# A change to a kernel

A Trainium2 kernel in raw Bass. Each change is traced through the code before it is run; then its result is given, and at the end why.

## The inputs

From the reference program:

~~~python
kernel_name = 'mk_decoder_preln_d1_seqx_r8_2ffd64'
~~~

The reference program's inputs, by name, type and shape:

~~~text
x: float32 [8, 256, 128]
ctx_1024: float32 [8, 512, 128]
L0_attn_Wq: float32 [128, 128]
L0_attn_Wk: float32 [128, 128]
L0_attn_Wv: float32 [128, 128]
L0_attn_bias_table: float32 [255, 16]
L0_attn_ln_gamma: float32 [128]
L0_attn_ln_beta: float32 [128]
L0_xattn_ln_m_g: float32 [128]
L0_xattn_ln_m_b: float32 [128]
L0_xattn_ln_l_g: float32 [128]
L0_xattn_ln_l_b: float32 [128]
L0_xattn_Wq: float32 [128, 1024]
L0_xattn_Wkv: float32 [128, 2048]
L0_xattn_Wout: float32 [1024, 128]
L0_ffn_Wg: float32 [8, 128]
L0_ffn_W1: float32 [8, 128, 512]
L0_ffn_W2: float32 [8, 256, 128]
~~~

## The kernel

This version passes the check below. Parts that the changes do not touch are left out, as marked.

~~~python
from contextlib import ExitStack
import concourse.bass as bass
import concourse.mybir as mybir
from concourse.alu_op_type import AluOpType as ALU
F32 = mybir.dt.float32
F32R = mybir.dt.float32r
U32 = mybir.dt.uint32
ACT = mybir.ActivationFunctionType
AX = mybir.AxisListType
P = 128
B, S, E = 8, 256, 128
C = 512
H = 16
D_SELF = E // H
D_CROSS = 64
EPS = 1e-5
QT = S // P
NT = B * QT
KC = C // P
L = C + S
KT = L // P
HALF = L // 2
PAIRS = H // 2
G = H // 4
N_EXP, TOP, I_FF = 8, 2, 256
N_TOK = B * S
CAP = int(N_TOK * TOP * 1.25 / N_EXP)
def wait(engine, sem, value):
# ... lines 29 to 35 stand in the diff
            return es.enter_context(nc.sbuf_tensor(name, shape, dt))
        def sem(name):
            return es.enter_context(nc.semaphore(name))
        x_all = sb("x_all", [P, NT, E])
        o_all = sb("o_all", [P, NT, E])
        xnT_all = sb("xnT_all", [P, N_TOK])
        ident = sb("ident", [P, P])
# ... lines 43 to 46 left out
        score = es.enter_context(nc.psum_tensor("score", [P, 2, 1024], F32))
        tr_a = es.enter_context(nc.psum_tensor("tr_a", [P, 512], F32))
        tr_b = es.enter_context(nc.psum_tensor("tr_b", [P, 512], F32))
        av = es.enter_context(nc.psum_tensor("av", [P, 512], F32))
        misc = es.enter_context(nc.psum_tensor("misc", [P, 512], F32))
        with ExitStack() as attentions:
# ... lines 53 to 66 stand in the diff
            rsum = at("rsum", [P, 4, 4])
            rinv = at("rinv", [P, 4, 4])
            probs = at("probs", [P, 4, 4 * S])
            probsT = at("probsT", [P, 2, 2 * KT * S])
            avT = at("avT", [P, 2, S])
            prepare(nc, es, sb, sem, locals())
            self_attention(nc, sb, sem, locals())
            latents(nc, sb, sem, locals())
# ... lines 75 to 83 stand in the diff
        ctx_sb = v["probs"][:].rearrange("p u (t e) -> p (u t) e", e=E)
        xn = v["o_all"]
        kv_full = tmp("kv_full", [P, 2, C])
# ... lines 87 to 127 stand in the diff
                pool.wait_ge(rstd_ready, 2 * k + 1)
                pool.tensor_tensor(rstd[:, 0:n, :], rstd[:, 0:n, :], half_neg[:, 0:n, :], ALU.pow).then_inc(rstd_ready, 1)
        @block.vector
        def _(dve):
            count = [0]
            def link(ins, hold):
                count[0] += 1
                ins.then_inc(vec, 1)
# ... lines 136 to 145 stand in the diff
            for t in range(NT):
                last = dve.bn_aggr(mv[:, t, :], stats[:, t, :])
                if t < NT - 1:
                    link(last, False)
            last.then_inc(var_ready, 1)
            dve.wait_ge(rstd_ready, 2)
# ... lines 152 to 157 stand in the diff
            for t in range(B * KC):
                last = dve.bn_aggr(mv[:, t, :], stats[:, t, :])
                if t < B * KC - 1:
                    link(last, False)
            last.then_inc(var_ready, 1)
            dve.wait_ge(rstd_ready, 4)
            for t in range(B * KC):
                dve.tensor_scalar(ctx_sb[:, t, :], ctx_sb[:, t, :], mv[:, t, 0:1], rstd[:, t, :],
                                  ALU.subtract, ALU.mult).then_inc(ctx_normed, 1)
# ... lines 167 to 177 stand in the diff
        @block.tensor
        def _(pe):
            pe.wait_ge(wc_loaded, 32)
            for h in range(H):
                r = slice(64 * (h % 2), 64 * (h % 2) + 64)
                at = (h % 2) * 512 + (h // 2) % 4 * P
# ... lines 184 to 186 left out
            pe.wait_ge(consts, 4)
            for k in range(NT // 4):
                if k >= 2:
                    pe.wait_ge(xt_free, k - 1)
                pe.wait_ge(x_normed, 4 * k + 4)
# ... lines 192 to 197 stand in the diff
                    pe.wait_ge(tr_free, b - 1)
                pe.wait_ge(ctx_normed, KC * (b + 1))
                for k in range(KC):
                    m = pe.transpose(bank[:, k * P:(k + 1) * P], ctx_sb[:, b * KC + k, :], ident[:])
                m.then_inc(tr_done, 1)
        @block.scalar
        def _(act):
            act.dma_start(wq_c_sb[:], v["wq_c"]).then_inc(wc_loaded, 16)
# ... lines 206 to 216 stand in the diff
                act.wait_ge(mt_done, k + 1)
                act.activation(mt_all[:, 0, 8 * k:8 * k + 8, :].rearrange("p (h o) e -> p o h e", o=2),
                               score[:, k, :].rearrange("p (o h e) -> p o h e", o=2, e=E), ACT.Copy,
                               scale=D_CROSS ** -0.5).then_inc(mt_hi, 1)
# ... lines 221 to 227 stand in the diff
                act.wait_ge(tr_done, b + 1)
                if b >= 2:
                    act.wait_ge(kv_lo, b - 1)
                act.activation(kv_full[:, b % 2, :], bank[:], ACT.Identity, scale=gb_cols[:, 0:1],
                               bias=gb_cols[:, 1:2]).then_inc(tr_free, 1)
# ... lines 233 to 285 stand in the diff
                        at = half * 512 + k * P
                        m = pe.transpose(bank[:, k * P:(k + 1) * P], probs[:, u % 4, at:at + P], ident[:])
                    m.then_inc(tr_done, 1)
            def attend(b, g):
                n = G * b + g
# ... lines 291 to 372 stand in the diff
                act.wait_ge(tr_done, 2 * n + 1)
                wait(act, av_done, G * b + g - 1)
                act.activation(probsT[:, g % 2, 0:4 * S].rearrange("p (k q) -> p k q", k=4)[:, :, qt * P:(qt + 1) * P],
# ... lines 376 to 441 stand in the diff
                dve.wait_ge(qk_done, U * b + u + 1)
                dve.tensor_reduce(nmax[:, u % 4, :], score[:, u % 2, :].rearrange("p (j k) -> p j k", j=4),
                                  axis=AX.X, op=ALU.max, negate=True).then_inc(max_done, 1)
            def evacuate_b(b, u):
                n, g, qt = U * b + u, u // QT, u % QT
                dve.wait_ge(tr_done, 2 * n + 2)
# ... lines 448 to 507 stand in the diff
    step(m)
    for t in range(n):
        m = dve.bn_aggr(mv[:, t, :], stats[:, t, :])
    m.then_inc(ready, 1)
def latents(nc, sb, sem, v):
    x_all, o_all, kvT, ident, gb_rows, gb_cols = (v[k] for k in ("x_all", "o_all", "kvT", "ident", "gb_rows", "gb_cols"))
    stats, mv, rstd, half_neg = (v[k] for k in ("stats", "mv", "rstd", "half_neg"))
    banks = (v["misc"], v["av"])
    with ExitStack() as own:
        full = own.enter_context(nc.sbuf_tensor("full", [P, NT // 4, 512], F32))
        step_done, var_ready, rstd_ready, latent_ready, tr_done, tr_free, hi_ready = (
            sem("l_" + n) for n in ("step_done", "var_ready", "rstd_ready", "latent_ready", "tr_done", "tr_free", "hi_ready"))
# ... lines 520 to 578 left out
    x_all, kvT, ident, mt_all, wv_all, wo_all = (v[k] for k in ("x_all", "kvT", "ident", "mt_all", "wv_all", "wo_all"))
    score, tr_a, tr_b, av, misc = (v[k] for k in ("score", "tr_a", "tr_b", "av", "misc"))
    nmax, rsum, rinv, probs, probsT, avT = (v[k] for k in ("nmax", "rsum", "rinv", "probs", "probsT", "avT"))
    IT = B * PAIRS // 2
    ITB = PAIRS // 2
    U = 4
    HI_LO = ((0, 0), (0, 1), (1, 0))
    with ExitStack() as own:
        def tmp(name, shape, dt=F32):
            return own.enter_context(nc.sbuf_tensor(name, shape, dt))
# ... lines 589 to 592 left out
        qk_done, max_done, exp_done, inv_done, p_ready = (sem("c_" + n) for n in ("qk_done", "max_done", "exp_done", "inv_done", "p_ready"))
        tr_done, ta_free, tb_free, av_done, avT_ready = (sem("c_" + n) for n in ("tr_done", "ta_free", "tb_free", "av_done", "avT_ready"))
        misc_full, misc_free, out_added, q_split = (sem("c_" + n) for n in ("misc_full", "misc_free", "out_added", "q_split"))
        weights_staged, tokens_staged, norm_called = (sem("c_" + n) for n in ("weights_staged", "tokens_staged", "norm_called"))
        block = own.enter_context(nc.Block())
        OUT0, Q1, V01, V23, OUT1, V45, Q2 = range(7)
        VALUES = (V01, V23, V45)
        R = 7
        def use(i, k):
            if isinstance(i, int) and i == 0:
                return 1 + (Q1, V01, V23, V45, Q2).index(k)
            return R * i + k - 1
# ... lines 605 to 625 left out
            def transposes(p, u):
                n = U * p + u
                pe.wait_ge(p_ready, n + 1)
                for half, bank, free in ((0, tr_a, ta_free), (1, tr_b, tb_free)):
                    wait(pe, free, n)
                    for k in range(KT // 2):
                        at = half * HALF + k * P
                        m = pe.transpose(bank[:, k * P:(k + 1) * P], probs[:, u % 4, at:at + P], ident[:])
                    m.then_inc(tr_done, 1)
# ... lines 635 to 720 left out
            def exponentials(p, u):
                n = U * p + u
                act.wait_ge(max_done, n + 1)
                if not isinstance(n, int) or n >= 4:
                    act.wait_ge(tr_done, 2 * n - 6)
                act.activation(probs[:, u, 0:L].rearrange("p (a k) -> p a k", a=2),
                               score[:, u % 2, :].rearrange("p (a k) -> p a k", a=2)[:, :, 0:HALF], ACT.Exp,
                               bias=nmax[:, u, 0:1], accum_out=rsum[:, u, 0:1]).then_inc(exp_done, 1)
            def evacuate_a(p, par, u):
                n, h, qt = U * p + u, u // 2, u % 2
                act.wait_ge(tr_done, 2 * n + 1)
                wait(act, av_done, p - 1)
                act.activation(probsT[:, par, KT * h * S:(KT * h + 3) * S].rearrange("p (k q) -> p k q", k=3)[:, :, qt * P:(qt + 1) * P],
                               tr_a[:, 0:HALF].rearrange("p (k q) -> p k q", k=3), ACT.Copy).then_inc(ta_free, 1)
            def evacuate_av(p, par):
                act.wait_ge(av_done, p + 1)
                wait(act, out_added, p - 1)
                act.activation(avT[:, par, :], av[:, 0:S], ACT.Copy).then_inc(avT_ready, 1)
# ... lines 739 to 794 left out
            def maxima(p, u):
                dve.wait_ge(qk_done, U * p + u + 1)
                dve.tensor_reduce(nmax[:, u, 0:1], score[:, u % 2, :].rearrange("p (a k) -> p a k", a=2)[:, :, 0:HALF],
                                  axis=AX.XY, op=ALU.max, negate=True).then_inc(max_done, 1)
            def evacuate_b(p, par, u):
                n, h, qt = U * p + u, u // 2, u % 2
                dve.wait_ge(tr_done, 2 * n + 2)
                wait(dve, av_done, p - 1)
                dve.tensor_copy(probsT[:, par, (KT * h + 3) * S:(KT * h + 6) * S].rearrange("p (k q) -> p k q", k=3)[:, :, qt * P:(qt + 1) * P],
                                tr_b[:, 0:HALF].rearrange("p (k q) -> p k q", k=3)).then_inc(tb_free, 1)
# ... lines 805 to 813 left out
            def add_output(i, n, at):
                dve.wait_ge(misc_full, at + 1)
                wait(dve, out_added, n)
                x = x_all[:, bass.ds((i // ITB) * QT, QT), :]
                dve.tensor_tensor(x, misc[:, 0:S].rearrange("p (t e) -> p t e", t=QT), x, ALU.add).then_inc(out_added, 1)
# ... lines 819 to 860 left out
            def batch(b, first=False):
                if not first:
                    pool.wait_ge(misc_full, use(ITB * b - 1, V45) + 1)
                pool.dma_start(kv[:], kvT[:, :, bass.ds(b, 1), :].rearrange("p a o l -> p a (o l)")).then_inc(tokens_staged, 16)
                for p in range(PAIRS):
                    for u in range(U):
                        divide(PAIRS * b + p, u)
# ... lines 868 to 870 left out
def experts(nc, sb, sem, v):
    x_all, o_all, xnT_all, ident = (v[k] for k in ("x_all", "o_all", "xnT_all", "ident"))
    stats, mv, rstd, half_neg = (v[k] for k in ("stats", "mv", "rstd", "half_neg"))
    misc, av, tr_a, tr_b, score = (v[k] for k in ("misc", "av", "tr_a", "tr_b", "score"))
    TT = N_TOK // 512
    with ExitStack() as own:
        def tmp(name, shape, dt=F32):
            return own.enter_context(nc.sbuf_tensor(name, shape, dt))
# ... lines 879 to 881 left out
        xnT = tmp("xnT_parts", [P, 2, N_TOK], F32R)
        w2_sb = tmp("w2_sb", [P, 2, 2, E])
        hid = tmp("hid", [P, 2, 2, 512])
        before = tmp("before", [P, P])
# ... lines 886 to 899 left out
        step_done, var_ready, rstd_ready, normed, tr_done, tr_free = (
            sem("e_" + n) for n in ("step_done", "var_ready", "rstd_ready", "normed", "tr_done", "tr_free"))
        consts, w1_hi, w1_lo, x_hi, x_lo, logits_done, chosen_ready, places_done, gap_ready, gate_exp, wg_loaded, w_loaded = (
            sem("e_" + n) for n in ("consts", "w1_hi", "w1_lo", "x_hi", "x_lo", "logits_done", "chosen_ready", "places_done", "gap_ready", "gate_exp", "wg_loaded", "w_loaded"))
# ... lines 904 to 1067 left out
        def _(act):
# ... lines 1069 to 1072 left out
            for k in range(NT // 4):
                act.wait_ge(tr_done, k + 1)
                act.activation(xnT_all[:, 512 * k:512 * k + 512], (tr_a, tr_b)[k % 2][:], ACT.Copy).then_inc(tr_free, 1)
            for k in range(NT // 4):
                act.wait_ge(tr_free, k + 1)
                act.activation(xnT[:, 0, 512 * k:512 * k + 512], xnT_all[:, 512 * k:512 * k + 512], ACT.Copy).then_inc(x_hi, 1)
# ... lines 1079 to 1081 left out
            def gelu(n, tt):
                for f in range(2):
                    act.wait_ge(up_done, 2 * n + f + 1)
                    wait(act, down_done, n - 1)
                    act.activation(hid[:, tt % 2, f, :], score[:, f, 0:512], ACT.Gelu).then_inc(gelu_done, 1)
# ... lines 1087 to 1091 left out
_INS = {
    "x_in": lambda a: a["x"].reshape(B * S, E),
    "ctx_in": lambda a: a["ctx_1024"].reshape(B * C, E),
# ... lines 1095 to 1101 stand in the diff
    "wo_c": lambda a: a["L0_xattn_Wout"].reshape(PAIRS, P, E).transpose(1, 0, 2),
    "wg": lambda a: a["L0_ffn_Wg"].T,
    "w1": lambda a: a["L0_ffn_W1"],
    "w2": lambda a: a["L0_ffn_W2"],
}
def kernel(**inputs):
    import numpy as np
    import concourse.bacc as bacc
    from concourse.bass_utils import run_bass_kernel_spmd
    a = {k: np.asarray(x) for k, x in inputs.items()}
# ... lines 1112 to 1117 stand in the diff
    build(nc, out=out, **aps)
    r = run_bass_kernel_spmd(nc, [arrays], core_ids=[0])
    return r.results[0]["out"].reshape(B, S, E)
~~~

## The check

Each version is built for the chip and then run in the instruction-level simulator with its race detector on. The run must end, and the outputs must be finite and agree with the reference within bounds. A version can fail by a data race, a semaphore race, a deadlock, NaN or inf, wrong values, a read of memory that it has not written, or a refusal by the build. The simulator fills memory that was never written with NaN and refuses most reads of bytes that still belong to an earlier tile.

## Change 1, to the kernel above

~~~diff
--- before.py
+++ after.py
@@ -29,7 +29,7 @@
     if isinstance(value, int) and value <= 0:
         return
     engine.wait_ge(sem, value)
-def build(nc, x_in, ctx_in, wq_s, wk_s, wv_s, line_in, ln_rows, ln_cols, wq_c, wk_c, wv_c, wo_c, wg, w1, w2, out):
+def build(nc, x_in, ctx_in, wq_s, wk_s, wv_s, line_in, row_masks, ln_rows, ln_cols, wq_c, wk_c, wv_c, wo_c, wg, w1, w2, out):
     es = ExitStack()
     with es:
         def sb(name, shape, dt=F32):
@@ -53,14 +53,13 @@
             def at(name, shape, dt=F32):
                 return attentions.enter_context(nc.sbuf_tensor(name, shape, dt))
             kvT = at("kvT", [P, 2, B, L], F32R)
-            bias = at("bias", [P, QT, H, S])
             mt_all = at("mt_all", [P, 2, H, E], F32R)
             wv_all = at("wv_all", [P, 2, H * D_CROSS], F32R)
             wo_all = at("wo_all", [P, PAIRS, E])
-            wq_sb = at("wq_sb", [P, E])
-            wk_sb = at("wk_sb", [P, E])
-            wv_sb = at("wv_sb", [P, 4 * P])
-            head_mask = at("head_mask", [P, H])
+            wq_stack = at("wq_stack", [P, G, P])
+            wk_stack = at("wk_stack", [P, G, P])
+            v_all = at("v_all", [P, NT, E])
+            masks = at("masks", [P, 8])
             gb_rows = at("gb_rows", [P, 2, E])
             gb_cols = at("gb_cols", [P, 4])
             nmax = at("nmax", [P, 4, 4])
@@ -75,9 +74,9 @@
             cross_attention(nc, sb, sem, locals())
         experts(nc, sb, sem, locals())
 def prepare(nc, es, sb, sem, v):
-    x_all, kvT, bias, mt_all, ident, misc, score = (v[k] for k in ("x_all", "kvT", "bias", "mt_all", "ident", "misc", "score"))
+    x_all, kvT, mt_all, ident, misc, score = (v[k] for k in ("x_all", "kvT", "mt_all", "ident", "misc", "score"))
     stats, mv, rstd, half_neg, xnT_all = (v[k] for k in ("stats", "mv", "rstd", "half_neg", "xnT_all"))
-    head_mask, gb_cols, gb_rows = v["head_mask"], v["gb_cols"], v["gb_rows"]
+    gb_cols, gb_rows = v["gb_cols"], v["gb_rows"]
     with ExitStack() as own:
         def tmp(name, shape):
             return own.enter_context(nc.sbuf_tensor(name, shape, F32))
@@ -87,41 +86,46 @@
         wv_full = tmp("wv_full", [P, H * D_CROSS])
         wq_c_sb = tmp("wq_c_sb", [P, PAIRS, E])
         wk_c_sb = tmp("wk_c_sb", [P, PAIRS, E])
+        wq_sb = tmp("wq_sb", [P, E])
+        wk_sb = tmp("wk_sb", [P, E])
+        wv_sb = tmp("wv_sb", [P, E])
+        mirror = tmp("mirror", [P, P])
+        v_rev = tmp("v_rev", [P, NT, E])
         line = tmp("line", [H, 2 * S])
-        line_dram = nc.dram_tensor("line_dram", (H, P, 2 * S), F32)
+        bias = v["probsT"][:].rearrange("p a (h k) -> p (a h) k", k=S + P)
+        line_dram = nc.dram_tensor("line_dram", (H, 2 * S), F32)
         x_loaded, ctx_loaded, wc_loaded, w_loaded = sem("x_loaded"), sem("ctx_loaded"), sem("wc_loaded"), sem("w_loaded")
-        line_loaded, line_made, line_stored, bias_loaded = sem("line_loaded"), sem("line_made"), sem("line_stored"), sem("bias_loaded")
+        line_loaded, line_made, line_stored, bias_loaded = sem("line_loaded"), sem("line_made"), sem("line_stored"), (sem("bias_a_loaded"), sem("bias_b_loaded"))
         consts, vec, var_ready, rstd_ready = sem("consts"), sem("p_vec"), sem("p_var_ready"), sem("p_rstd_ready")
-        mt_hi, wv_hi, kv_hi, kv_lo = sem("mt_hi"), sem("wv_hi"), sem("kv_hi"), sem("kv_lo")
-        x_normed, xt_done, xt_free, wv_cleared = sem("x_normed"), sem("xt_done"), sem("xt_free"), sem("wv_cleared")
+        mt_hi, mt_lo, wv_hi, kv_hi, kv_lo = sem("mt_hi"), sem("mt_lo"), sem("wv_hi"), sem("kv_hi"), sem("kv_lo")
+        x_normed, xt_done, xt_free, stacked = sem("x_normed"), sem("xt_done"), sem("xt_free"), sem("stacked")
+        v_done, v_free, rev_done, rev_free, shift_done = sem("v_done"), sem("v_free"), sem("rev_done"), sem("rev_free"), sem("shift_done")
         ctx_normed, mt_done, tr_done, tr_free = sem("ctx_normed"), sem("mt_done"), sem("p_tr_done"), sem("p_tr_free")
         block = own.enter_context(nc.Block())
         @block.sync
         def _(sp):
             sp.dma_start(x_all[:], v["x_in"].rearrange("(t p) e -> p t e", p=P)).then_inc(x_loaded, 16)
-            sp.dma_start(line[:, S:2 * S - 1], v["line_in"]).then_inc(line_loaded, 16)
+            sp.dma_start(line[:, 0:S - 1], v["line_in"]).then_inc(line_loaded, 16)
             sp.dma_start(ctx_sb[:], v["ctx_in"].rearrange("(t p) e -> p t e", p=P)).then_inc(ctx_loaded, 16)
-            sp.wait_ge(line_made, 2)
-            sp.dma_start(line_dram.ap(), line[:].rearrange("h (o k) -> h o k", o=1).to_broadcast([H, P, 2 * S])).then_inc(line_stored, 16)
+            sp.wait_ge(line_made, 1)
+            sp.dma_start(line_dram.ap(), line[:]).then_inc(line_stored, 16)
             sp.wait_ge(line_stored, 16)
-            for qt in range(QT):
-                window = bass.AP(line_dram, S - 1 - qt * P, [[2 * S - 1, P], [2 * S * P, H], [1, S]])
-                sp.dma_start(bias[:, qt], window).then_inc(bias_loaded, 16)
-            sp.wait_ge(bias_loaded, 16 * QT)
-            sp.wait_ge(w_loaded, 16 * 7)
+            for half in range(2):
+                window = bass.AP(line_dram, half * (H // 2) * 2 * S, [[1, P], [2 * S, H // 2], [1, S + P]])
+                sp.dma_start(bias[:, half * (H // 2):(half + 1) * (H // 2), :], window).then_inc(bias_loaded[half], 16)
+            for half in range(2):
+                sp.wait_ge(bias_loaded[half], 16)
+            sp.wait_ge(w_loaded, 16 * 8)
         @block.gpsimd
         def _(pool):
             pool.memset(ident[:], 0.0).then_inc(consts, 1)
-            pool.memset(head_mask[:], 1.0).then_inc(consts, 1)
+            pool.memset(mirror[:], 0.0).then_inc(consts, 1)
             pool.memset(half_neg[:], -0.5).then_inc(consts, 1)
             pool.wait_ge(consts, 3)
             pool.affine_select(out=ident[:], in_=ident[:], compare_op=ALU.not_equal, fill=1.0,
                                base=0, pattern=[[-1, P]], channel_multiplier=1).then_inc(consts, 1)
-            pool.affine_select(out=head_mask[:], in_=head_mask[:], compare_op=ALU.is_ge, fill=0.0,
-                               base=0, pattern=[[-D_SELF, H]], channel_multiplier=1).then_inc(consts, 1)
-            pool.wait_ge(consts, 5)
-            pool.affine_select(out=head_mask[:], in_=head_mask[:], compare_op=ALU.is_ge, fill=0.0,
-                               base=D_SELF - 1, pattern=[[D_SELF, H]], channel_multiplier=-1).then_inc(consts, 1)
+            pool.affine_select(out=mirror[:], in_=mirror[:], compare_op=ALU.not_equal, fill=1.0,
+                               base=1 - P, pattern=[[1, P]], channel_multiplier=1).then_inc(consts, 1)
             for k, n in enumerate((NT, B * KC)):
                 pool.wait_ge(var_ready, k + 1)
                 pool.tensor_scalar(rstd[:, 0:n, :], mv[:, 0:n, 1:2], EPS, 1.0, ALU.add, ALU.mult).then_inc(rstd_ready, 1)
@@ -136,10 +140,8 @@
                 if hold:
                     dve.wait_ge(vec, count[0])
                 return ins
-            dve.memset(v["wv_sb"][:], 0.0).then_inc(wv_cleared, 1)
             dve.wait_ge(line_loaded, 16)
-            dve.tensor_copy(line[:, 0:S], line[:, S:S + 1].to_broadcast([H, S])).then_inc(line_made, 1)
-            dve.memset(line[:, 2 * S - 1:2 * S], 0.0).then_inc(line_made, 1)
+            dve.tensor_copy(line[:, S - 1:2 * S], line[:, S - 2:S - 1].to_broadcast([H, S + 1])).then_inc(line_made, 1)
             dve.wait_ge(x_loaded, 16)
             for t in range(NT):
                 link(dve.bn_stats(stats[:, t, :], x_all[:, t, :]), t == NT - 1)
@@ -152,6 +154,14 @@
             for t in range(NT):
                 dve.tensor_scalar(xn[:, t, :], x_all[:, t, :], mv[:, t, 0:1], rstd[:, t, :],
                                   ALU.subtract, ALU.mult).then_inc(x_normed, 1)
+            dve.wait_ge(w_loaded, 16 * 8)
+            for dst, src, by in ((v["wq_stack"], wq_sb, E ** -0.5), (v["wk_stack"], wk_sb, 1.0)):
+                dve.tensor_scalar(dst[:].rearrange("p g (j c d) -> p (g j) c d", j=4, c=4),
+                                  src[:].rearrange("p (h o d) -> p h o d", o=1, d=D_SELF).to_broadcast([P, H, 4, D_SELF]),
+                                  by, None, ALU.mult).then_inc(stacked, 1)
+            for k in range(NT // 4):
+                dve.wait_ge(rev_done, k + 1)
+                dve.tensor_copy(v_rev[:, 4 * k:4 * k + 4, :], (v["tr_a"], v["tr_b"])[k % 2][:].rearrange("p (t e) -> p t e", t=4)).then_inc(rev_free, 1)
             dve.wait_ge(ctx_loaded, 16)
             for t in range(B * KC):
                 link(dve.bn_stats(stats[:, t, :], ctx_sb[:, t, :]), t == B * KC - 1)
@@ -167,11 +177,16 @@
             for k in range(2):
                 dve.wait_ge(mt_hi, k + 1)
                 for o in range(2):
-                    dve.scalar_tensor_tensor(out=mt_all[:, 1, 8 * k + o:8 * k + 8:2, :],
+                    m = dve.scalar_tensor_tensor(out=mt_all[:, 1, 8 * k + o:8 * k + 8:2, :],
                                              in0=score[:, k, 512 * o:512 * o + 512].rearrange("p (h e) -> p h e", e=E), scalar=D_CROSS ** -0.5,
                                              in1=mt_all[:, 0, 8 * k + o:8 * k + 8:2, :].bitcast(F32), op0=ALU.mult, op1=ALU.subtract)
+                m.then_inc(mt_lo, 1)
             dve.wait_ge(wv_hi, 1)
             dve.tensor_tensor(v["wv_all"][:, 1, :], wv_full[:], v["wv_all"][:, 0, :].bitcast(F32), ALU.subtract)
+            for k in range(2 * QT):
+                dve.wait_ge(shift_done, k + 1)
+                dve.tensor_copy(v["o_all"][:].rearrange("p (b t) (h d) -> p t h b d", t=QT, d=D_SELF)[:, k % 2, (k // 2) * 8:(k // 2) * 8 + 8],
+                                score[:, k // 2, (k % 2) * 512:(k % 2) * 512 + 512].rearrange("p (h b d) -> p h b d", h=8, b=B))
             for b in range(B):
                 dve.wait_ge(kv_hi, b + 1)
                 dve.tensor_tensor(kvT[:, 1, b, 0:C], kv_full[:, b % 2, :], kvT[:, 0, b, 0:C].bitcast(F32), ALU.subtract).then_inc(kv_lo, 1)
@@ -192,6 +207,34 @@
                 for j in range(4):
                     m = pe.transpose((v["tr_a"], v["tr_b"])[k % 2][:, j * P:(j + 1) * P], xn[:, 4 * k + j, :], ident[:])
                 m.then_inc(xt_done, 1)
+            pe.wait_ge(w_loaded, 16 * 8)
+            for k in range(NT // 4):
+                pe.wait_ge(xt_free, NT // 4)
+                if k >= 2:
+                    pe.wait_ge(v_free, k - 1)
+                for j in range(4):
+                    t = 4 * k + j
+                    m = pe.matmul((v["tr_a"], v["tr_b"])[k % 2][:, j * P:(j + 1) * P], xnT_all[:, t * P:(t + 1) * P], wv_sb[:], start=True, stop=True)
+                m.then_inc(v_done, 1)
+            pe.wait_ge(consts, 5)
+            for k in range(NT // 4):
+                pe.wait_ge(v_free, NT // 4)
+                if k >= 2:
+                    pe.wait_ge(rev_free, k - 1)
+                pe.matmul((v["tr_a"], v["tr_b"])[k % 2][:], mirror[:], v["v_all"][:, 4 * k:4 * k + 4, :].rearrange("p t e -> p (t e)"),
+                          start=True, stop=True).then_inc(rev_done, 1)
+            pe.wait_ge(rev_free, NT // 4)
+            pe.wait_ge(mt_lo, 2)
+            for half in range(2):
+                pe.wait_ge(bias_loaded[half], 16)
+                for qt in range(QT):
+                    for h in range(8 * half, 8 * half + 8):
+                        for kt in range(QT):
+                            at = P * (1 - kt) + P * qt
+                            m = pe.matmul(score[:, half, qt * 512 + (h % 8) * 64:qt * 512 + (h % 8) * 64 + 64], bias[:, h, at:at + P],
+                                          v_rev[:].rearrange("p (b t) e -> p t b e", t=QT)[:, kt, :, h * D_SELF:(h + 1) * D_SELF],
+                                          start=kt == 0, stop=kt == 1)
+                    m.then_inc(shift_done, 1)
             for b in range(B):
                 bank = (misc, v["av"])[b % 2]
                 if b >= 2:
@@ -206,11 +249,10 @@
             act.dma_start(wk_c_sb[:], v["wk_c"]).then_inc(wc_loaded, 16)
             act.dma_start(gb_cols[:], v["ln_cols"]).then_inc(w_loaded, 16)
             act.dma_start(gb_rows[:], v["ln_rows"].rearrange("(o k) e -> o k e", o=1).to_broadcast([P, 2, E])).then_inc(w_loaded, 16)
-            act.dma_start(v["wq_sb"][:], v["wq_s"]).then_inc(w_loaded, 16)
-            act.dma_start(v["wk_sb"][:], v["wk_s"]).then_inc(w_loaded, 16)
-            act.wait_ge(wv_cleared, 1)
-            act.dma_start(v["wv_sb"].rearrange("p (h c) -> p h c", c=32)[:, :, 0:D_SELF],
-                          v["wv_s"].rearrange("p (h c) -> p h c", c=D_SELF)).then_inc(w_loaded, 16)
+            act.dma_start(wq_sb[:], v["wq_s"]).then_inc(w_loaded, 16)
+            act.dma_start(wk_sb[:], v["wk_s"]).then_inc(w_loaded, 16)
+            act.dma_start(wv_sb[:], v["wv_s"]).then_inc(w_loaded, 16)
+            act.dma_start(v["masks"][:], v["row_masks"]).then_inc(w_loaded, 16)
             act.dma_start(wv_full[:], v["wv_c"]).then_inc(w_loaded, 16)
             act.dma_start(v["wo_all"][:], v["wo_c"]).then_inc(w_loaded, 16)
             for k in range(2):
@@ -221,7 +263,11 @@
             for k in range(NT // 4):
                 act.wait_ge(xt_done, k + 1)
                 act.activation(xnT_all[:, 512 * k:512 * k + 512], (v["tr_a"], v["tr_b"])[k % 2][:], ACT.Copy).then_inc(xt_free, 1)
-            act.wait_ge(w_loaded, 16 * 7)
+            for k in range(NT // 4):
+                act.wait_ge(v_done, k + 1)
+                act.activation(v["v_all"][:, 4 * k:4 * k + 4, :], (v["tr_a"], v["tr_b"])[k % 2][:].rearrange("p (t e) -> p t e", t=4),
+                               ACT.Copy).then_inc(v_free, 1)
+            act.wait_ge(w_loaded, 16 * 8)
             act.activation(v["wv_all"][:, 0, :], wv_full[:], ACT.Copy).then_inc(wv_hi, 1)
             for b in range(B):
                 bank = (misc, v["av"])[b % 2]
@@ -233,53 +279,41 @@
                 act.wait_ge(tr_free, b + 1)
                 act.activation(kvT[:, 0, b, 0:C], kv_full[:, b % 2, :], ACT.Copy).then_inc(kv_hi, 1)
 def self_attention(nc, sb, sem, v):
-    xnT_all, o_all, bias, ident, head_mask = (v[k] for k in ("xnT_all", "o_all", "bias", "ident", "head_mask"))
-    wq_sb, wk_sb, wv_sb = v["wq_sb"], v["wk_sb"], v["wv_sb"]
+    xnT_all, o_all, v_all, ident, masks = (v[k] for k in ("xnT_all", "o_all", "v_all", "ident", "masks"))
+    wq_stack, wk_stack = v["wq_stack"], v["wk_stack"]
     score, tr_a, tr_b, av, misc = (v[k] for k in ("score", "tr_a", "tr_b", "av", "misc"))
-    nmax, rsum, rinv, probs, probsT, avT = (v[k] for k in ("nmax", "rsum", "rinv", "probs", "probsT", "avT"))
+    nmax, probs, probsT, avT = (v[k] for k in ("nmax", "probs", "probsT", "avT"))
     U = G * QT
     with ExitStack() as own:
-        def tmp(name, shape):
-            return own.enter_context(nc.sbuf_tensor(name, shape, F32))
-        xnT = tmp("xnT", [P, S])
-        q_next = tmp("q_next", [P, S])
-        qT = tmp("qT", [P, S])
-        kT = tmp("kT", [P, S])
-        q_scale = tmp("q_scale", [P, 1])
-        k_diag = tmp("k_diag", [P, H, S])
-        v_pad = tmp("v_pad", [P, QT, 4 * P])
-        qk_done, max_done, exp_done, inv_done, p_ready = (sem("s_" + n) for n in ("qk_done", "max_done", "exp_done", "inv_done", "p_ready"))
-        tr_done, ta_free, tb_free, av_done, avT_ready = (sem("s_" + n) for n in ("tr_done", "ta_free", "tb_free", "av_done", "avT_ready"))
-        scale_ready, misc_full, misc_free, q_ready, kd_ready, x_staged = (sem("s_" + n) for n in ("scale_ready", "misc_full", "misc_free", "q_ready", "kd_ready", "x_staged"))
+        def tmp(name, shape, dt=F32):
+            return own.enter_context(nc.sbuf_tensor(name, shape, dt))
+        high = tmp("high", [P, 2, S], F32R)
+        q_parts = tmp("q_parts", [P, G, S], F32R)
+        k_parts = tmp("k_parts", [P, 2, S])
+        k_diag = tmp("k_diag", [P, G, 4, S], F32R)
+        v_pad = tmp("v_pad", [P, QT, G, 4, 32])
+        sum_inv = tmp("sum_inv", [P, QT, 4, 1])
+        share = tmp("share", [P, QT, 4, D_SELF])
+        qk_done, max_done, exp_done, high_ready, k_ready, kd_ready = (sem("s_" + n) for n in ("qk_done", "max_done", "exp_done", "high_ready", "k_ready", "kd_ready"))
+        tr_done, ta_free, tb_free, av_done, avT_ready, v_ready = (sem("s_" + n) for n in ("tr_done", "ta_free", "tb_free", "av_done", "avT_ready", "v_ready"))
+        proj_done, out_full, out_free, divided, cleared = (sem("s_" + n) for n in ("proj_done", "out_full", "out_free", "divided", "cleared"))
         block = own.enter_context(nc.Block())
-        OUT2, V0, OUT3, V1, OUT0, PROJECT, OUT1 = range(7)
-        R = 7
-        def use(b, k):
-            if isinstance(b, int) and b == -1:
-                return 0
-            if isinstance(b, int) and b == 0 and k == V0:
-                return 1
-            if isinstance(b, int) and b == B - 1 and k == OUT1:
-                return R * b + k - 2
-            if isinstance(b, int) and b == B:
-                return R * (B - 1) + (5 if k == OUT2 else 6)
-            return R * b + k - 1
+        def known(x):
+            return isinstance(x, int)
         @block.tensor
         def _(pe):
             def scores(b, u):
                 g, qt, n = u // QT, u % QT, U * b + u
-                if u == 0:
-                    pe.wait_ge(q_ready, b + 1)
                 if qt == 0:
                     pe.wait_ge(kd_ready, G * b + g + 1)
                 wait(pe, exp_done, n - 1)
                 for j in range(2):
-                    m = pe.matmul(score[:, u % 2, j * 512:(j + 1) * 512], qT[:, qt * P:(qt + 1) * P],
-                                  k_diag[:, 4 * g + 2 * j:4 * g + 2 * j + 2, :], start=True, stop=True)
+                    m = pe.matmul(score[:, u % 2, j * 512:(j + 1) * 512], q_parts[:, g, qt * P:(qt + 1) * P],
+                                  k_diag[:, g, 2 * j:2 * j + 2, :], start=True, stop=True)
                 m.then_inc(qk_done, 1)
             def transposes(b, u):
                 n = U * b + u
-                pe.wait_ge(p_ready, n + 1)
+                pe.wait_ge(exp_done, n + 1)
                 for half, bank, free in ((0, tr_a, ta_free), (1, tr_b, tb_free)):
                     wait(pe, free, n)
                     for k in range(4):
@@ -291,82 +325,67 @@
                 pe.wait_ge(ta_free, QT * n + QT)
                 pe.wait_ge(tb_free, QT * n + QT)
                 wait(pe, avT_ready, n)
-                if g == 0:
-                    pe.wait_ge(misc_free, use(b, V1) + 1)
+                pe.wait_ge(v_ready, n + 1)
                 for kt in range(QT):
                     for j in range(4):
-                        m = pe.matmul(av[32 * j:32 * j + 32, 0:S], v_pad[:, kt, (4 * g + j) * 32:(4 * g + j + 1) * 32],
+                        m = pe.matmul(av[32 * j:32 * j + 32, 0:S], v_pad[:, kt, g, j, :],
                                       probsT[:, g % 2, (2 * j + kt) * S:(2 * j + kt + 1) * S],
                                       start=kt == 0, stop=kt == QT - 1, tile_position=(0, 32 * j))
                 m.then_inc(av_done, 1)
-            def natural(b, g, at):
-                wait(pe, misc_free, at)
+            def natural(b, g):
+                splits = G * b + G + 3 + g
+                wait(pe, k_ready, min(splits, G * B) if known(splits) else splits)
+                wait(pe, out_free, G * b + g)
                 pe.wait_ge(avT_ready, G * b + g + 1)
                 for qt in range(QT):
                     m = pe.transpose(misc[:, qt * P:(qt + 1) * P], avT[:, g % 2, qt * P:(qt + 1) * P], ident[:])
-                m.then_inc(misc_full, 1)
-            def project_qk(b):
-                wait(pe, misc_free, use(b, PROJECT))
-                pe.wait_ge(x_staged, b + 2)
-                pe.matmul(misc[:, 0:S], wq_sb[:], xnT[:], start=True, stop=True)
-                pe.matmul(misc[:, S:2 * S], wk_sb[:], xnT[:], start=True, stop=True).then_inc(misc_full, 1)
-            def project_v(b, kt):
-                wait(pe, misc_free, use(b, (V0, V1)[kt]))
-                pe.matmul(misc[:], xnT[:, kt * P:(kt + 1) * P], wv_sb[:], start=True, stop=True).then_inc(misc_full, 1)
-            def batch(b, first=False, last=False):
-                scores(b, 0)
-                if not first:
-                    attend(b - 1, 2)
-                    transposes(b - 1, 6)
-                scores(b, 1)
-                if not first:
-                    transposes(b - 1, 7)
-                    natural(b - 1, 2, use(b, OUT2))
-                scores(b, 2)
-                if not first:
-                    attend(b - 1, 3)
-                transposes(b, 0)
-                project_v(b, 0)
-                scores(b, 3)
-                transposes(b, 1)
-                if not first:
-                    natural(b - 1, 3, use(b, OUT3))
-                project_v(b, 1)
-                scores(b, 4)
-                attend(b, 0)
-                transposes(b, 2)
-                scores(b, 5)
-                transposes(b, 3)
-                natural(b, 0, use(b, OUT0))
-                scores(b, 6)
-                attend(b, 1)
-                transposes(b, 4)
-                if not last:
-                    project_qk(b)
-                scores(b, 7)
-                transposes(b, 5)
-                natural(b, 1, use(b, OUT1))
-            project_qk(-1)
-            batch(0, first=True)
+                m.then_inc(out_full, 1)
+            def project(b, g):
+                wait(pe, k_ready, G * b + g)
+                wait(pe, out_free, G * (b - 1) - 2 + g)
+                for k, w in enumerate((wq_stack, wk_stack)):
+                    m = pe.matmul(misc[:, k * S:(k + 1) * S], w[:, g, :], xnT_all[:, bass.ds(b * S, S)], start=True, stop=True)
+                m.then_inc(proj_done, 1)
+            def slot(b, u, first=False, last=False):
+                if u < U:
+                    scores(b, u)
+                if u % 2:
+                    if not last and u < U:
+                        project(b + 1, u // 2)
+                else:
+                    if u >= 6:
+                        natural(b, (u - 6) // 2)
+                    elif not first:
+                        natural(b - 1, (u + 2) // 2)
+                    if u >= 4:
+                        if (u - 4) // 2 < G:
+                            attend(b, (u - 4) // 2)
+                    elif not first:
+                        attend(b - 1, (u + 4) // 2)
+                if u >= 2:
+                    if u - 2 < U:
+                        transposes(b, u - 2)
+                elif not first:
+                    transposes(b - 1, U + u - 2)
+            for g in range(G):
+                project(0, g)
+            for u in range(U):
+                slot(0, u, first=True)
             with pe.Fori(1, B - 1) as b:
-                batch(b)
-            batch(B - 1, last=True)
-            attend(B - 1, 2)
-            transposes(B - 1, 6)
-            transposes(B - 1, 7)
-            natural(B - 1, 2, use(B, OUT2))
-            attend(B - 1, 3)
-            natural(B - 1, 3, use(B, OUT3))
+                for u in range(U):
+                    slot(b, u)
+            for u in range(U + 5):
+                slot(B - 1, u, last=True)
         @block.scalar
         def _(act):
             def exponentials(b, u):
                 n = U * b + u
                 act.wait_ge(max_done, n + 1)
-                if not isinstance(n, int) or n >= 4:
+                if not known(n) or n >= 4:
                     act.wait_ge(tr_done, 2 * n - 6)
                 for j in range(4):
                     m = act.activation(probs[:, u % 4, j * S:(j + 1) * S], score[:, u % 2, j * S:(j + 1) * S], ACT.Exp,
-                                       bias=nmax[:, u % 4, j:j + 1], accum_out=rsum[:, u % 4, j:j + 1])
+                                       bias=nmax[:, u % 4, j:j + 1])
                 m.then_inc(exp_done, 1)
             def evacuate_a(b, u):
                 n, g, qt = U * b + u, u // QT, u % QT
@@ -376,66 +395,38 @@
                                tr_a[:].rearrange("p (k q) -> p k q", k=4), ACT.Copy).then_inc(ta_free, 1)
             def evacuate_av(b, g):
                 act.wait_ge(av_done, G * b + g + 1)
+                wait(act, out_full, G * b + g - 1)
                 act.activation(avT[:, g % 2, :], av[:, 0:S], ACT.Copy).then_inc(avT_ready, 1)
-            def evacuate_qk(b):
-                act.wait_ge(misc_full, use(b, PROJECT) + 1)
-                wait(act, q_ready, b + 1)
-                wait(act, kd_ready, G * b + G)
-                act.activation(q_next[:], misc[:, 0:S], ACT.Copy)
-                act.activation(kT[:], misc[:, S:2 * S], ACT.Copy).then_inc(misc_free, 1)
-            def evacuate_v(b, kt):
-                act.wait_ge(misc_full, use(b, (V0, V1)[kt]) + 1)
-                wait(act, av_done, G * b)
-                act.activation(v_pad[:, kt, :], misc[:], ACT.Copy).then_inc(misc_free, 1)
-            def evacuate_natural(b, g, at):
-                act.wait_ge(misc_full, at + 1)
-                act.activation(o_all[:, bass.ds(QT * b, QT), g * 32:(g + 1) * 32].rearrange("p t (j c) -> p t j c", c=D_SELF),
-                               misc[:, 0:S].rearrange("p (t j c) -> p t j c", t=QT, j=4)[:, :, :, 0:D_SELF],
-                               ACT.Copy).then_inc(misc_free, 1)
-            def batch(b, first=False, last=False):
-                if not first:
-                    evacuate_av(b - 1, 2)
-                    evacuate_a(b - 1, 6)
-                exponentials(b, 0)
-                if not first:
-                    evacuate_a(b - 1, 7)
-                    evacuate_natural(b - 1, 2, use(b, OUT2))
-                exponentials(b, 1)
-                if not first:
-                    evacuate_av(b - 1, 3)
-                evacuate_a(b, 0)
-                evacuate_v(b, 0)
-                exponentials(b, 2)
-                evacuate_a(b, 1)
-                if not first:
-                    evacuate_natural(b - 1, 3, use(b, OUT3))
-                evacuate_v(b, 1)
-                exponentials(b, 3)
-                evacuate_av(b, 0)
-                evacuate_a(b, 2)
-                exponentials(b, 4)
-                evacuate_a(b, 3)
-                evacuate_natural(b, 0, use(b, OUT0))
-                exponentials(b, 5)
-                evacuate_av(b, 1)
-                evacuate_a(b, 4)
-                if not last:
-                    evacuate_qk(b)
-                exponentials(b, 6)
-                evacuate_a(b, 5)
-                evacuate_natural(b, 1, use(b, OUT1))
-                exponentials(b, 7)
-            evacuate_qk(-1)
-            batch(0, first=True)
+            def high_parts(b, g):
+                act.wait_ge(proj_done, G * b + g + 1)
+                for k in range(2):
+                    m = act.activation(high[:, k, :], misc[:, k * S:(k + 1) * S], ACT.Copy, scale=masks[:, 5 + 2 * k:6 + 2 * k])
+                m.then_inc(high_ready, 1)
+            def slot(b, u, first=False, last=False):
+                if u % 2 and u < U and not last:
+                    high_parts(b + 1, u // 2)
+                if u >= 2:
+                    if u - 2 < U:
+                        evacuate_a(b, u - 2)
+                elif not first:
+                    evacuate_a(b - 1, U + u - 2)
+                if u % 2 == 0:
+                    if u >= 4:
+                        if (u - 4) // 2 < G:
+                            evacuate_av(b, (u - 4) // 2)
+                    elif not first:
+                        evacuate_av(b - 1, (u + 4) // 2)
+                if u < U:
+                    exponentials(b, u)
+            for g in range(G):
+                high_parts(0, g)
+            for u in range(U):
+                slot(0, u, first=True)
             with act.Fori(1, B - 1) as b:
-                batch(b)
-            batch(B - 1, last=True)
-            evacuate_av(B - 1, 2)
-            evacuate_a(B - 1, 6)
-            evacuate_a(B - 1, 7)
-            evacuate_natural(B - 1, 2, use(B, OUT2))
-            evacuate_av(B - 1, 3)
-            evacuate_natural(B - 1, 3, use(B, OUT3))
+                for u in range(U):
+                    slot(b, u)
+            for u in range(U + 5):
+                slot(B - 1, u, last=True)
         @block.vector
         def _(dve):
             def maxima(b, u):
@@ -448,60 +439,82 @@
                 wait(dve, av_done, G * b + g - 1)
                 dve.tensor_copy(probsT[:, g % 2, 4 * S:8 * S].rearrange("p (k q) -> p k q", k=4)[:, :, qt * P:(qt + 1) * P],
                                 tr_b[:].rearrange("p (k q) -> p k q", k=4)).then_inc(tb_free, 1)
-            def normalize(b, u):
-                n, g, qt = U * b + u, u // QT, u % QT
-                dve.wait_ge(exp_done, n + 1)
-                dve.reciprocal(rinv[:, u % 4, :], rsum[:, u % 4, :]).then_inc(inv_done, 1)
-                dve.wait_ge(inv_done, n + 1)
-                for j in range(4):
-                    m = dve.scalar_tensor_tensor(out=probs[:, u % 4, j * S:(j + 1) * S], in0=probs[:, u % 4, j * S:(j + 1) * S],
-                                                 scalar=rinv[:, u % 4, j:j + 1], in1=bias[:, qt, 4 * g + j, :],
-                                                 op0=ALU.mult, op1=ALU.add)
-                m.then_inc(p_ready, 1)
-            def batch(b, first=False):
+            def split(b, g):
+                n = G * b + g
+                dve.wait_ge(high_ready, n + 1)
+                wait(dve, qk_done, U * (b - 1) + QT * (g + 1))
+                dve.scalar_tensor_tensor(out=q_parts[:, g, :], in0=misc[:, 0:S], scalar=masks[:, 4:5], in1=high[:, 0, :].bitcast(F32),
+                                         op0=ALU.mult, op1=ALU.add)
+                wait(dve, kd_ready, n - 1)
+                dve.scalar_tensor_tensor(out=k_parts[:, g % 2, :], in0=misc[:, S:2 * S], scalar=masks[:, 6:7], in1=high[:, 1, :].bitcast(F32),
+                                         op0=ALU.mult, op1=ALU.add).then_inc(k_ready, 1)
+            def add_output(b, g):
+                n = G * b + g
+                dve.wait_ge(out_full, n + 1)
+                out = misc[:, 0:S].rearrange("p (t j c) -> p t j c", t=QT, j=4)
+                dve.reciprocal(sum_inv[:], out[:, :, :, D_SELF:D_SELF + 1]).then_inc(divided, 1)
+                dve.wait_ge(divided, 2 * n + 1)
+                dve.tensor_tensor(share[:], out[:, :, :, 0:D_SELF], sum_inv[:].to_broadcast([P, QT, 4, D_SELF]), ALU.mult).then_inc(divided, 1)
+                dve.wait_ge(divided, 2 * n + 2)
+                o = o_all[:, bass.ds(QT * b, QT), g * 32:(g + 1) * 32].rearrange("p t (j c) -> p t j c", c=D_SELF)
+                dve.tensor_tensor(o, share[:], o, ALU.add).then_inc(out_free, 1)
+            def slot(b, u, first=False, last=False):
+                if u < U:
+                    maxima(b, u)
+                if u % 2:
+                    if not last and u < U:
+                        split(b + 1, u // 2)
+                elif u >= 6:
+                    add_output(b, (u - 6) // 2)
+                elif not first:
+                    add_output(b - 1, (u + 2) // 2)
+                if u >= 2:
+                    if u - 2 < U:
+                        evacuate_b(b, u - 2)
+                elif not first:
+                    evacuate_b(b - 1, U + u - 2)
+            for g in range(G):
+                split(0, g)
+            for u in range(U):
+                slot(0, u, first=True)
+            with dve.Fori(1, B - 1) as b:
                 for u in range(U):
-                    maxima(b, u)
-                    if u >= 2:
-                        evacuate_b(b, u - 2)
-                    elif not first:
-                        evacuate_b(b - 1, U + u - 2)
-                    if u >= 1:
-                        normalize(b, u - 1)
-                    elif not first:
-                        normalize(b - 1, U - 1)
-            batch(0, first=True)
-            with dve.Fori(1, B) as b:
-                batch(b)
-            evacuate_b(B - 1, U - 2)
-            normalize(B - 1, U - 1)
-            evacuate_b(B - 1, U - 1)
+                    slot(b, u)
+            for u in range(U + 5):
+                slot(B - 1, u, last=True)
         @block.gpsimd
         def _(pool):
-            def stage_x(b):
-                if not (isinstance(b, int) and b == -1):
-                    pool.wait_ge(misc_full, use(b, V1) + 1)
-                pool.tensor_copy(xnT[:], xnT_all[:, bass.ds(S * (b + 1), S)]).then_inc(x_staged, 1)
+            def stage_values(b, g):
+                wait(pool, av_done, G * (b - 1) + g + 1)
+                pool.tensor_copy(v_pad[:, :, g, :, 0:D_SELF],
+                                 v_all[:, bass.ds(QT * b, QT), g * 32:(g + 1) * 32].rearrange("p t (j c) -> p t j c", c=D_SELF)).then_inc(v_ready, 1)
             def spread_keys(b, g):
-                if not (isinstance(b, int) and b == -1):
-                    pool.wait_ge(qk_done, U * b + QT * (g + 1))
-                pool.tensor_tensor(k_diag[:, 4 * g:4 * g + 4, :],
-                                   kT[:].rearrange("p (o k) -> p o k", o=1).to_broadcast([P, 4, S]),
-                                   head_mask[:, 4 * g:4 * g + 4].rearrange("p (h o) -> p h o", o=1).to_broadcast([P, 4, S]),
+                pool.wait_ge(k_ready, G * b + g + 1)
+                pool.tensor_tensor(k_diag[:, g, :, :],
+                                   k_parts[:, g % 2:g % 2 + 1, :].to_broadcast([P, 4, S]),
+                                   masks[:, 0:4].rearrange("p (h o) -> p h o", o=1).to_broadcast([P, 4, S]),
                                    ALU.mult).then_inc(kd_ready, 1)
-            def next_batch(b):
-                stage_x(b)
-                pool.wait_ge(misc_free, use(b, PROJECT) + 1)
-                for g in range(G - 1):
-                    spread_keys(b, g)
-                if not (isinstance(b, int) and b == -1):
-                    pool.wait_ge(qk_done, U * b + U)
-                pool.tensor_tensor(qT[:], q_next[:], q_scale[:].to_broadcast([P, S]), ALU.mult).then_inc(q_ready, 1)
-                spread_keys(b, G - 1)
-            pool.memset(q_scale[:], E ** -0.5).then_inc(scale_ready, 1)
-            pool.wait_ge(scale_ready, 1)
-            next_batch(-1)
-            with pool.Fori(0, B - 1) as b:
-                next_batch(b)
+            def batch(b):
+                stage_values(b, 2)
+                spread_keys(b + 1, 0)
+                stage_values(b, 3)
+                spread_keys(b + 1, 1)
+                stage_values(b + 1, 0)
+                spread_keys(b + 1, 2)
+                stage_values(b + 1, 1)
+                spread_keys(b + 1, 3)
+            pool.memset(v_pad[:], 0.0).then_inc(cleared, 1)
+            pool.wait_ge(cleared, 1)
+            pool.memset(v_pad[:, :, :, :, D_SELF:D_SELF + 1], 1.0).then_inc(cleared, 1)
+            for g in range(G):
+                spread_keys(0, g)
+            stage_values(0, 0)
+            stage_values(0, 1)
+            batch(0)
+            with pool.Fori(1, B - 1) as b:
+                batch(b)
+            stage_values(B - 1, 2)
+            stage_values(B - 1, 3)
 def norm_stats(dve, step, x, n, stats, mv, ready):
     for t in range(n):
         m = dve.bn_stats(stats[:, t, :], x[:, t, :])
@@ -1095,7 +1108,7 @@
     "wq_s": lambda a: a["L0_attn_Wq"].T,
     "wk_s": lambda a: a["L0_attn_Wk"].T,
     "wv_s": lambda a: a["L0_attn_Wv"].T,
-    "line_in": lambda a: a["L0_attn_bias_table"][::-1].T,
+    "line_in": lambda a: a["L0_attn_bias_table"].T,
     "wq_c": lambda a: a["L0_xattn_Wq"].T.reshape(PAIRS, P, E).transpose(1, 0, 2),
     "wk_c": lambda a: a["L0_xattn_Wkv"][:, :H * D_CROSS].T.reshape(PAIRS, P, E).transpose(1, 0, 2),
     "wv_c": lambda a: a["L0_xattn_Wkv"][:, H * D_CROSS:],
@@ -1112,6 +1125,10 @@
     arrays = {k: np.ascontiguousarray(lay(a)) for k, lay in _INS.items()}
     arrays["ln_rows"] = np.stack([a["L0_attn_ln_gamma"], a["L0_attn_ln_beta"]])
     arrays["ln_cols"] = np.stack([a["L0_xattn_ln_m_g"], a["L0_xattn_ln_m_b"], a["L0_xattn_ln_l_g"], a["L0_xattn_ln_l_b"]], axis=1)
+    row = np.arange(P)
+    low_q, low_k = row % 32 // 16, row % 16 // 8
+    arrays["row_masks"] = np.stack([*(row // 32 == j for j in range(4)), low_q, 1 - 2 * low_q, low_k, 1 - 2 * low_k],
+                                   axis=1).astype(np.float32)
     nc = bacc.Bacc("TRN2", target_bir_lowering=False, num_devices=1)
     aps = {k: nc.dram_tensor(k, x.shape, mybir.dt.from_np(x.dtype), kind="ExternalInput").ap() for k, x in arrays.items()}
     out = nc.dram_tensor("out", (B * S, E), F32, kind="ExternalOutput").ap()
~~~

### Trace

**Step 1. Hunks in order.**
- `build` gains `row_masks`; drops `bias`, `head_mask`, the persistent `wq_sb`/`wk_sb`/`wv_sb`; adds `wq_stack`, `wk_stack`, `v_all`, `masks`.
- `prepare`: bias becomes a view of `probsT`; `line_dram` shrinks to `(H, 2*S)`; `mirror`, `v_rev` are new. New sems: `mt_lo`, `stacked`, `v_*`, `rev_*`, `shift_done`, two `bias_loaded`. Pool builds `mirror`. DVE stacks weights, copies `v_rev`, writes `o_all`. PE adds value, mirror and shift matmuls on `tr_a`, `tr_b`, `score`. `w_loaded` total is 8 DMAs.
- `self_attention`: projections into `misc`, high/low split, a sum column in `v_pad`, `slot` schedule, normalisation after AV.
- Host: `line_in` unreversed, `row_masks` built.

**Step 2. Does the new bias line hold the old values?** D_SELF is 128/16 = 8. Old index for query q, key k was 255-q+k in the reversed line, giving table[255+q-k] for k>q, else table[254]. New: `bias[p,h,x]` = line[p+x], at most 127+383 = 510 < 512. Mirror has ones at p+i = 127, so `v_rev[p]` is key row 127-p. For kt=0, at=128+128qt, index is q-k+255. For kt=1, at=128qt, index is again q-k+255. Entries 0..254 are the table, and 255..511 copy column 254. The values agree.

**Step 3. Is the view legal and free?** probsT holds 2·3072 floats and each half splits into 8·384, so `(a h)` has a uniform stride 384. The highest slice end is 256+128 = 384. Nothing else printed in prepare uses probsT (`ctx_sb` is probs). Each half has its own semaphore and PE waits 16 on it. The window DMAs follow `line_stored` 16, and the store follows `line_made` 1, whose single producer is the copy after `line_loaded`. Closed by those waits.

**Step 4. Constants and weights.** Three memsets take consts to 3, the ident select to 4, the mirror select to 5. Transposes need ident at 4; mirror matmuls wait 5. Each select reads a buffer cleared before `wait_ge(consts, 3)`. The eight ACT DMAs are gb_cols, gb_rows, wq, wk, wv, masks, wv_full, wo: 128 increments, matching all `16 * 8` waits.

**Step 5. Banks in prepare.** Value matmuls wait `xt_free` 4, so xnT_all is complete and tr_a/tr_b are drained. k=2 waits `v_free` 1, k=3 waits 2. Mirror matmuls wait `v_free` 4, then `rev_free` 1 and 2. Shift matmuls wait `rev_free` 4 and `mt_lo` 2; DVE raises mt_lo only after `mt_hi`, so ACT's reads of score are over too. Each bank (half, qt) takes 8 groups of 64 columns, each closed before the next `start` clears bits. DVE reads a bank only after its `shift_done`, with k = 2·half+qt on both sides.

**Step 6. o_all also serves as `xn`. Can the shift output overwrite it early?** The transposes precede the shifts, and matmuls complete in program order. `shift_done` 1 therefore covers them. The h,b,d copy matches the PSUM order and covers all 16 tiles and 128 columns.

**Step 7. Can prepare lock up?** DVE waits for rev_done before context statistics. PE reaches it after act's xt and v evacuations, and act needs first `mt_done`, issued first by PE, then `xt_done` and `v_done`. PE then waits mt_lo; DVE gets there through ctx_normed and mt_hi, with nothing later required from PE. Context transposes come afterwards. No cycle.

**Step 8. Score arithmetic.** Rows are 32j+8c+d. low_q is 0,0,1,1 over c and low_k is 0,1,0,1. `high` is plus or minus the rounded value; adding misc times the low mask gives round(x), or x-round(x). Four copies yield hh, hl, lh, ll, and mask columns 0..3 select the head. q carries E^-0.5 from the stack. k_diag and q_parts are both F32R. `ACT.Copy` with a `[P,1]` scale is new beside the earlier `Identity` use. The Trainium skill describes ACTIVATE scale as an immediate or a per-partition pointer; the builder's treatment of Copy is not printed.

**Step 9. misc alternates.** Before natural(b,0) at slot 6, splits through (b+1,2) exist: 4b+7, equal to the wait. natural(b,1): 4b+8; g=2: 4b+9; g=3: 4b+10. For B-1 the minimum caps it at 32. Project(b+1,g) waits out_free 4b-2+g: g=0 follows natural(b-1,1), count 4b-2; g=3 follows natural(b,0), count 4b+1. At b=0 only g=3 waits, for 1, and natural(0,0) precedes it. The split waits high_ready, so ACT and DVE do not meet in the bank.

**Step 10. Reuse of staging buffers.** high: project n waits k_ready n, so split n-1 has read it. q_parts g: split waits 8(b-1)+2(g+1), the old group's last score; k_diag's writer waits k_ready, which inherits this. k_parts parity: kd_ready n-1 covers n-2. probs: tr_done 2n-6 covers n-4. probsT: av_done n-1 covers n-2. avT: out_full n-1 covers natural n-2. share: out_full n+1 depends on out_free n, so the previous final add has ended. sum_inv's RAW closes at divided 2n+1, and share's at 2n+2.

**Step 11. Values and their sum column.** v_pad is zeroed, `cleared` 1 is waited, then column 8 becomes 1; staging writes only 0..7, so later v_ready covers both. Stage (b,g) waits av_done 4(b-1)+g+1, attend of the same group one batch earlier. Rows 9..31 are zero, so avT is finite. The transposed column 8 is the exponential sum. Dividing and adding the bias product equals the old `probs*rinv + bias` times V.

**Step 12. Does the schedule turn over?** Slot (b,0): attend(b-1,2), transposes(b-1,6). Pool can stage (b,2) from it, then spread (b+1,0) after slot 1's split. Stage (b,3) needs attend at slot 2; (b+1,0) slot 4; (b+1,1) slot 6. Split (b+1,3) at slot 7 needs spread (b+1,1), available after slot 3. Prologue split (0,2) needs kd_ready 1, pool's first spread. Attend at u uses evacuations of u-3, issued at slot u-1. The last batch runs u=8..12: attend 2 and 3 at 8 and 10, transposes 6 and 7 at 8 and 9, natural 1, 2, 3 at 8, 10, 12. Pool batches 0..6, then stages (7,2),(7,3): 32 v_ready, 32 kd_ready.

**Step 13. Space.** Persistent buffers total about 161 KB, prepare adds about 29 KB, near 190,000 bytes against about 212,800. Self-attention temporaries are about the same size. Wide margin.

**Step 14. Forecast.** No fault was found. The riskiest access is PE's reuse of misc between projections and transposes, closed by `wait(pe, k_ready, ...)` with `wait(pe, out_free, ...)`. Some doubt remains on the builder's acceptance of the pointer scale with Copy and the Pool write to F32R. The version is expected to pass.

Verdict before the run: it passes the check (chance of passing: 82 in 100).

### Result

The version passed the check.

## Why change 1 passed

A near version failed with a semaphore race:

~~~text
SemaphoreRace: PE (I-358) waits for semaphore $107 bias_loaded >= 16, which can be met by SP (I-58) (incremented it to 16) and also by SP (I-59) (incremented it to 32): on hardware the wait may pass after either.
~~~

From that version to this one:

~~~diff
--- before.py
+++ after.py
@@ -96,5 +96,5 @@
         line_dram = nc.dram_tensor("line_dram", (H, 2 * S), F32)
         x_loaded, ctx_loaded, wc_loaded, w_loaded = sem("x_loaded"), sem("ctx_loaded"), sem("wc_loaded"), sem("w_loaded")
-        line_loaded, line_made, line_stored, bias_loaded = sem("line_loaded"), sem("line_made"), sem("line_stored"), sem("bias_loaded")
+        line_loaded, line_made, line_stored, bias_loaded = sem("line_loaded"), sem("line_made"), sem("line_stored"), (sem("bias_a_loaded"), sem("bias_b_loaded"))
         consts, vec, var_ready, rstd_ready = sem("consts"), sem("p_vec"), sem("p_var_ready"), sem("p_rstd_ready")
         mt_hi, mt_lo, wv_hi, kv_hi, kv_lo = sem("mt_hi"), sem("mt_lo"), sem("wv_hi"), sem("kv_hi"), sem("kv_lo")
@@ -113,6 +113,7 @@
             for half in range(2):
                 window = bass.AP(line_dram, half * (H // 2) * 2 * S, [[1, P], [2 * S, H // 2], [1, S + P]])
-                sp.dma_start(bias[:, half * (H // 2):(half + 1) * (H // 2), :], window).then_inc(bias_loaded, 16)
-            sp.wait_ge(bias_loaded, 32)
+                sp.dma_start(bias[:, half * (H // 2):(half + 1) * (H // 2), :], window).then_inc(bias_loaded[half], 16)
+            for half in range(2):
+                sp.wait_ge(bias_loaded[half], 16)
             sp.wait_ge(w_loaded, 16 * 8)
         @block.gpsimd
@@ -226,5 +227,5 @@
             pe.wait_ge(mt_lo, 2)
             for half in range(2):
-                pe.wait_ge(bias_loaded, 16 * half + 16)
+                pe.wait_ge(bias_loaded[half], 16)
                 for qt in range(QT):
                     for h in range(8 * half, 8 * half + 8):
~~~

The place that could most easily have broken is the load of the bias windows. Two DMAs fill the two halves of `bias`, issued back to back by SP with no wait between them, and PE starts on the first half before it asks for the second. Here each half has its own semaphore: the DMA does `.then_inc(bias_loaded[half], 16)`, PE does `pe.wait_ge(bias_loaded[half], 16)`, and each semaphore has one producer.

The near version sent both increments to one `bias_loaded`. PE's first wait, `pe.wait_ge(bias_loaded, 16 * half + 16)` with half 0, asked for 16. The message says that SP (I-58), reaching 16, or SP (I-59), reaching 32, can meet it. The deciding rule is in the Trainium skill's "DMA: Bandwidth & Descriptors": two DMAs in flight on one semaphore can fill each other's count, because their engines finish independently, so 16 does not prove that the first half has landed. Issue by one engine does not order completion. The near version's wait for 32 needed both full increments; only the partial wait was unsafe.

The rest holds by printed waits: `mt_lo` and `shift_done` guard `score`, and `k_ready` with `out_free` guards `misc`. The simulator's pass does not itself prove a chip run, which was not run.

The trace in hindsight. The forecast was right. Step 3 decided the risk the near version exposes: "Each half has its own semaphore and PE waits 16 on it". It did not say that a shared count would be ambiguous, but its fact is the one that closes the race. Steps 9, 10 and 12 close the `misc` hand-offs, the buffer reuse and the schedule; their counts recompute, among them 4b+7 to 4b+10, the cap of 32, and 32 increments each of `v_ready` and `kd_ready`. The pass settles both doubts of step 14 for the build and simulator: `ACT.Copy` with a `[P,1]` scale and the Pool write to an F32R `k_diag` were accepted. Two steps lean on left-out lines: the space sum, where the margin is wide, and step 7, since the lines of PE that raise `mt_done` (184 to 186) are not printed.

To carry over. When a load is split so that a consumer can start on the first part, check that each DMA in flight has its own semaphore, that the consumer waits for the full total, or that the later increment is ordered after the consumer's wait or after the increments it counts; with neither order, a partial count on a shared semaphore does not say which DMA landed.
